# A change to a kernel

A Trainium2 kernel in raw Bass. Each change is traced through the code before it is run; then its result is given, and at the end why.

## The inputs

The reference program's inputs, by name, type and shape:

~~~text
x: float32 [128, 384, 14, 14]
L0_conv_qw: float32 [256, 384]
L0_conv_qb: float32 [256]
L0_conv_q_s: float32 [256]
L0_conv_q_t: float32 [256]
L0_conv_kw: float32 [256, 384]
L0_conv_kb: float32 [256]
L0_conv_k_s: float32 [256]
L0_conv_k_t: float32 [256]
L0_conv_vw: float32 [1024, 384]
L0_conv_vb: float32 [1024]
L0_conv_v_s: float32 [1024]
L0_conv_v_t: float32 [1024]
L0_conv_lvw: float32 [1024, 3, 3]
L0_conv_lvb: float32 [1024]
L0_conv_lv_s: float32 [1024]
L0_conv_lv_t: float32 [1024]
L0_conv_th1w: float32 [8, 8]
L0_conv_th1b: float32 [8]
L0_conv_th2w: float32 [8, 8]
L0_conv_th2b: float32 [8]
L0_conv_ab: float32 [8, 196]
L0_conv_pw: float32 [384, 1024]
L0_conv_pb: float32 [384]
L0_conv_p_s: float32 [384]
L0_conv_p_t: float32 [384]
~~~

## The kernel

This version passes the check below. Parts that the changes do not touch are left out, as marked.

~~~python
import numpy as np
import concourse.bass as bass
from concourse import mybir
from contextlib import ExitStack
BATCH, DIM, RES = 128, 384, 14
PIX = RES * RES
NH, KD, D = 8, 32, 128
DH = NH * D
GROUPS, GC = 32, DIM // 32
P = 128
PAIRS = BATCH // 2
CT = DIM // P
QT = NH * KD // P
VT = DH // P
COLS = 2 * PIX
HP = NH * RES
PITCH = RES + 1
HALF = RES // 2 * PITCH
HR = P // KD
VPAD = 32 * PITCH
ACC_ROWS = 2 * RES + 1
IMG = (RES + 1) * RES
ACC = ACC_ROWS * RES
WINDOW = (2 * RES - 1) * RES
BANK = 512
TAPS = [k for k in range(9) if k != 4]
SCALE = KD ** -0.5
EPS = 1e-5
NPAR = 3 * 12 + 3 * CT + 3 * VT + 9 * VT
def build(nc, A, out):
    f32, f32r = mybir.dt.float32, mybir.dt.float32r
    ALU, ACT = mybir.AluOpType, mybir.ActivationFunctionType
    MUL, ADD, SUB = ALU.mult, ALU.add, ALU.subtract
    with ExitStack() as ctx:
        def sb(name, shape, dt=f32):
            return ctx.enter_context(nc.sbuf_tensor(name, shape, dt))
        def over(name, shape, skip=0):
            with nc.sbuf_tensor(f"{name}_skip", [P, max(skip, 1)], f32) if skip else ExitStack():
                with nc.sbuf_tensor(name, shape, f32r) as tensor:
                    return tensor
        def sem(name):
            return ctx.enter_context(nc.semaphore(name))
        w_hi = sb("w_hi", [P, CT, 12 * P], f32r)
        w_lo = sb("w_lo", [P, CT, 12 * P], f32r)
        wp_hi = sb("wp_hi", [P, VT, DIM], f32r)
        wp_lo = sb("wp_lo", [P, VT, DIM], f32r)
        par = sb("par", [P, NPAR])
        th1 = sb("th1", [P, QT, NH])
        bias = sb("bias", [HP, WINDOW])
        kron2 = sb("kron2", [HP, NH, RES])
        ident = sb("ident", [P, P])
        g_sum = sb("g_sum", [P, GROUPS])
        g_bc = sb("g_bc", [GROUPS, P])
# ... lines 54 to 57 left out
        mv = sb("mv", [P, 2, 2])
        mean_sq = sb("mean_sq", [P, 2])
        gs = sb("gs", [GROUPS, 2, 2])
        g_msq = sb("g_msq", [GROUPS, 2])
        g_var = sb("g_var", [GROUPS, 2])
        g_val = sb("g_val", [GROUPS, 2, 2])
        ab = sb("ab", [P, 2, 2])
# ... lines 65 to 70 left out
        q_hi = over("q_hi", [P, 2 * RES, QT, HP])
# ... lines 72 to 79 left out
        o_lo = over("o_lo", [P, VT, COLS])
        stage_wp = sb("stage_wp", [P, VT * COLS])
        q_lo = over("q_lo", [P, 2 * RES, QT, HP], VT // 2 * ACC)
        shared = sb("shared", [P, VT * ACC + 4 * DH + CT * COLS])
        psA = ctx.enter_context(nc.psum_tensor("psA", [P, 2, BANK], f32))
        psL = ctx.enter_context(nc.psum_tensor("psL", [P, 2, BANK], f32))
        psM = ctx.enter_context(nc.psum_tensor("psM", [P, 2, BANK], f32))
        psP = ctx.enter_context(nc.psum_tensor("psP", [P, 2, BANK], f32))
        vt_at, res_at = VT * ACC, VT * ACC + 4 * DH
        acc = shared[:, 0:vt_at].rearrange("p (c n) -> p c n", c=VT)
        vt = shared[:, vt_at:res_at].rearrange("p (i j n) -> p i j n", i=2, j=2)
        res = shared[:, res_at:].rearrange("p (i k n) -> p i k n", i=2, k=CT)
        abx = shared[0:HP, vt_at:vt_at + WINDOW]
        kron1 = shared[0:HP, vt_at + WINDOW:vt_at + WINDOW + HP].rearrange("p (g i) -> p g i", g=NH)
# ... lines 94 to 97 left out
        def part(n, groups):
            v = par[:, at[0]:at[0] + n * groups]
            at[0] += n * groups
            return v.rearrange("p (a c) -> p a c", a=groups) if groups > 1 else v
# ... lines 102 to 104 left out
        taps = part(9, VT)
        th1r, th2r = small[:, 0:NH], small[:, NH:2 * NH]
        delta, th1b = small[:, 2 * NH:2 * NH + RES], small[:, 2 * NH + RES:2 * NH + RES + 1]
# ... lines 108 to 115 left out
        s_whi, s_wlo, s_wphi, s_wplo = sem("s_whi"), sem("s_wlo"), sem("s_wphi"), sem("s_wplo")
        s_ones, s_zero, s_biasmm = sem("s_ones"), sem("s_zero"), sem("s_biasmm")
        s_ready = sem("s_ready")
        s_v_mm, s_qk_mm, s_proj_mm = sem("s_v_mm"), sem("s_qk_mm"), sem("s_proj_mm")
        s_logit_mm, s_vt_mm = sem("s_logit_mm"), sem("s_vt_mm")
        s_mix_mm, s_av_mm = sem("s_mix_mm"), sem("s_av_mm")
        s_gsum_mm, s_gbc_mm = sem("s_gsum_mm"), sem("s_gbc_mm")
        s_v_sb, s_conv0, s_qk_sb, s_exp = sem("s_v_sb"), sem("s_conv0"), sem("s_qk_sb"), sem("s_exp")
        s_xhi, s_vt_sb, s_mix_sb, s_relu = sem("s_xhi"), sem("s_vt_sb"), sem("s_mix_sb"), sem("s_relu")
        s_conv, s_score, s_rinv = sem("s_conv"), sem("s_score"), sem("s_rinv")
        s_out, s_add, s_olo = sem("s_out"), sem("s_add"), sem("s_olo")
        s_bst, s_mv, s_msq, s_stat = sem("s_bst"), sem("s_mv"), sem("s_msq"), sem("s_stat")
        s_gs, s_gmsq, s_gvar = sem("s_gs"), sem("s_gmsq"), sem("s_gvar")
        s_gval, s_ab, s_xn = sem("s_gval"), sem("s_ab"), sem("s_xn")
        s_qhi_act, s_qhi_pool = sem("s_qhi_act"), sem("s_qhi_pool")
        s_qlo = sem("s_qlo")
        s_khi, s_klo = sem("s_khi"), sem("s_klo")
        s_res_free = sem("s_res_free")
        s_resb, s_rstd, s_xlo, s_mixw = sem("s_resb"), sem("s_rstd"), sem("s_xlo"), sem("s_mixw")
        block = ctx.enter_context(nc.Block())
        N_PAR_DMA = 7
        def keys(img, b):
            return probs[0:HP, img, b, :].rearrange("p (r w) -> p r w", w=PITCH)[:, :, 0:RES]
        def group(b):
            return b // 4
        def mixed(kt, g):
            return ((slice(None), slice(None), kt, slice(g * RES, (g + 1) * RES)),
                    q[:, kt, :].rearrange("p (b i) -> p b i", i=RES))
        POOL_HEADS = 5
        USES = [("vt", 0), ("mix", 0), ("vt", 1), ("mix", 1), ("vt", 2), ("mix", 2), ("vt", 3), ("mix", 3),
                ("mix", 4), ("mix", 5), ("mix", 6)]
        def logit_bank(n):
            return (psL if n % 4 < 2 else psM)[0:HP, n % 2, :]
        def mix_bank(use):
            return (psM if use % 4 < 2 else psL)[0:HALF, use % 2, :]
        def t_has_next(t):
            return not isinstance(t, int) or t < PAIRS - 1
        def wait_alone(eng, semaphore, value):
            eng.wait_ge(semaphore, value)
            eng.nop(nofuse=True)
        def rounds(eng, step):
            step(0, True, False)
            with eng.Fori(1, PAIRS - 1) as t:
                step(t, False, False)
            step(PAIRS - 1, False, True)
        @block.sync
        def _(sp):
            def load_x(t):
                sp.dma_start(xs[:, :, :, :].rearrange("p i k n -> p i (k n)"), x_pairs[t]).then_inc(s_x, 16)
            load_x(0)
            sp.dma_start(g_sum[:, :], A["g_sum"]).then_inc(s_gconst, 16)
            sp.dma_start(g_bc[:, :], A["g_bc"]).then_inc(s_gconst, 16)
            w_rows = A["wqkv"].rearrange("(p k) m -> k p m", p=P)
            for kt in range(CT):
                sp.dma_start(stage_w[:, kt, :], w_rows[kt]).then_inc(s_w[kt], 16)
            for dst, src in ((par[:, :], A["par"]), (th1[:, :, :], A["th1"]), (small[:, :], A["small"]),
                             (abx[:, :], A["abx"]), (ident[:, :], A["ident"]),
                             (mixw[HP:HP + 1, 0, :, :], A["th2b"]), (mixw[HP:HP + 1, 1, :, :], A["th2b"])):
                sp.dma_start(dst, src).then_inc(s_par, 16)
            sp.dma_start(stage_p, A["wp"].rearrange("(k p) m -> p k m", p=P)).then_inc(s_wp, 16)
            def residual(t):
                wait_alone(sp, s_logit_mm, 14 * PAIRS if isinstance(t, int) else 14 * (t + 1))
                sp.dma_start(res.rearrange("p i k n -> p i (k n)"), x_pairs[t - 1]).then_inc(s_res, 16)
            sp.nop(nofuse=True).then_inc(s_res_free, 1)
            def store(t):
                sp.wait_ge(s_out, 3 * t + 1)
                sp.dma_start(o_pairs[t - 1], res.rearrange("p i k n -> p i (k n)")).then_inc(s_store, 16)
                sp.wait_ge(s_store, 16 * t)
                sp.nop(nofuse=True).then_inc(s_res_free, 1)
            def step(t, first, last):
                if not last:
                    sp.wait_ge(s_xhi, t + 1)
                    sp.wait_ge(s_xlo, t + 1)
                    load_x(t + 1)
                if not first:
                    residual(t)
                    store(t)
            rounds(sp, step)
            residual(PAIRS)
            for m in range(CT):
                sp.wait_ge(s_out, 3 * (PAIRS - 1) + m + 2)
                sp.dma_start(o_tiles[PAIRS - 1, m], res[:, :, m, :]).then_inc(s_store, 16)
            sp.wait_ge(s_store, 16 * (PAIRS - 1 + CT))
        @block.tensor
        def _(pe):
            def split3(dst, wlo, whi, rlo, rhi, begin, end):
                for n, (w, r) in enumerate(((wlo, rhi), (whi, rlo), (whi, rhi))):
                    last = nc.tensor.matmul(dst, w, r, start=(begin and n == 0), stop=(end and n == 2))
                return last
            def qkv_tile(m, n):
                for c in range(CT):
                    col = slice(n * P, (n + 1) * P)
                    last = split3(psA[:, m % 2, 0:COLS], w_lo[:, c, col], w_hi[:, c, col],
                                  x_lo[:, :, c, :], x_hi[:, :, c, :], c == 0, c == CT - 1)
                return last
            def group_sums(p):
                pe.wait_ge(s_stat, p + 1)
                nc.tensor.matmul(psP[0:GROUPS, 1, 0:4], g_sum[:, :], mv[:, :, :].rearrange("p i s -> p (i s)"),
                                 start=True, stop=True).then_inc(s_gsum_mm, 1)
            def group_broadcast(p):
                pe.wait_ge(s_gval, p + 1)
                nc.tensor.matmul(psP[:, 1, 8:12], g_bc[:, :], g_val[:, :, :].rearrange("p i s -> p (i s)"),
                                 start=True, stop=True).then_inc(s_gbc_mm, 1)
            def project(t, m):
                if m == 0:
                    pe.wait_ge(s_out, 3 * (t - 1) + 1)
                elif m == 1:
                    pe.wait_ge(s_ab, t + 2 if t_has_next(t) else PAIRS)
                else:
                    pe.wait_ge(s_out, 3 * (t - 1) + 2)
                for c in range(VT):
                    if m == 0 and c % 2 == 0:
                        pe.wait_ge(s_olo, 8 * (t - 1) + 5 + c // 2)
                    col = slice(m * P, (m + 1) * P)
                    last = split3(psP[:, m % 2, 0:COLS], wp_lo[:, c, col], wp_hi[:, c, col],
                                  o_lo[:, c, :], o_hi[:, c, :], c == 0, c == VT - 1)
                last.then_inc(s_proj_mm, 1)
            pe.wait_ge(s_gconst, 32)
            group_sums(0)
            group_broadcast(0)
            def bias_table():
                pe.wait_ge(s_kron1, 1)
                nc.tensor.matmul(psP[0:HP, 0, 0:WINDOW], kron1[:, :, :].rearrange("p g i -> p (g i)"), abx[:, :],
                                 start=True, stop=True).then_inc(s_biasmm, 1)
            def step(t, first, last):
                if first:
# ... lines 242 to 255 left out
                    else:
                        pe.wait_ge(s_qk_sb, 4 * t + 3 + m)
                    qkv_tile(m, 4 + m).then_inc(s_v_mm, 1)
                if not last:
                    group_sums(t + 1)
                pe.wait_ge(s_klo, 2 * (t + 1))
                pe.wait_ge(s_qlo, 16 * (t + 1))
                for n in range(RES):
# ... lines 264 to 272 left out
                                        q_lo[:, img * RES + b, kt, :], q_hi[:, img * RES + b, kt, :],
                                        k_lo[:, kt, px], k_hi[:, kt, px], kt == 0, kt == QT - 1)
                    mm.then_inc(s_logit_mm, 1)
                    if n == 6 and not last:
                        group_broadcast(t + 1)
                if not first:
                    project(t, 0)
                def bank_free(use):
                    if use < 4:
                        pe.wait_ge(s_score, 28 * t + 22 + 2 * use)
                        return
                    i, (what, n) = (use - 4) // 11, USES[(use - 4) % 11]
                    if what == "vt":
                        pe.wait_ge(s_vt_sb, 8 * t + 4 * i + n + 1)
                    else:
                        pe.wait_ge(s_mix_sb, 14 * t + 7 * i + n + 1)
# ... lines 289 to 306 left out
                                                      mixw[0:HP + 1, img, 2 * n + b, :].rearrange("p (g i) -> p g i", g=NH),
                                                      start=True, stop=True)
                        mm.then_inc(s_mix_mm, 1)
                if not first:
                    project(t, 1)
                    project(t, 2)
                else:
                    pe.wait_ge(s_wplo, 1)
                for img in range(2):
                    pe.wait_ge(s_vt_sb, 8 * t + 4 * img + 4)
                    pe.wait_ge(s_mix_sb, 14 * t + 7 * img + 7)
                    for n in range(4):
                        u = 4 * img + n
                        if u < 2:
                            pe.wait_ge(s_v_sb, VT * t + 7 + u)
                        else:
                            pe.wait_ge(s_add, 8 * t + u - 1)
                        for e in range(2):
                            g = 2 * n + e
# ... lines 326 to 329 left out
                        mm.then_inc(s_av_mm, 1)
            rounds(pe, step)
            for m in range(CT):
                project(PAIRS, m)
        @block.scalar
        def _(act):
            def x_high(p):
                act.wait_ge(s_xn, 2 * (p + 1))
                nc.scalar.copy(x_hi[:, :, :, :], xs[:, :, :, :]).then_inc(s_xhi, 1)
            def weights_high(kt):
                act.wait_ge(s_w[kt], 16)
                nc.scalar.copy(w_hi[:, kt, :], stage_w[:, kt, :]).then_inc(s_whi, 1)
# ... lines 342 to 345 left out
            def conv_centre(t, c):
                act.wait_ge(s_v_sb, VT * t + c + 1)
                if c >= VT // 2:
                    act.wait_ge(s_logit_mm, 14 * t + 7)
                src = vpad[:, c, PITCH + 1:PITCH + 1 + ACC_ROWS * PITCH].rearrange("p (r w) -> p r w", w=PITCH)
                nc.scalar.activation(acc[:, c, :].rearrange("p (r w) -> p r w", w=RES), src[:, :, 0:RES],
                                     ACT.Identity, bias=l_t[:, c:c + 1], scale=taps[:, c, 4:5]).then_inc(s_conv0, 1)
            def relu(t, img, n):
                act.wait_ge(s_add, 8 * t + 4 * img + n + 1)
                nc.scalar.activation(o_hi[:, 2 * n:2 * n + 2, img * PIX:(img + 1) * PIX],
                                     acc[:, 2 * n:2 * n + 2, img * IMG:img * IMG + PIX], ACT.Relu).then_inc(s_relu, 1)
            act.wait_ge(s_ready, 1)
            def mixed_high(t, kt, g):
                act.wait_ge(s_qk_sb, 4 * t + kt + 1)
                dst, src = mixed(kt, g)
                nc.scalar.activation(q_hi[dst], src, ACT.Copy, scale=th1[:, kt, g:g + 1]).then_inc(s_qhi_act, 1)
            def key_high(t, kt):
                act.wait_ge(s_qk_sb, 4 * t + kt + 3)
                nc.scalar.copy(k_hi[:, kt, :], k[:, kt, :]).then_inc(s_khi, 1)
            def step(t, first, last):
                between_qk = {1: [(mixed_high, 0, 5)], 2: [(mixed_high, 0, 6)], 3: [(mixed_high, 0, 7)]}
                between_v = {0: [(mixed_high, 1, 5)], 1: [(conv_centre, 0), (mixed_high, 1, 6)],
                             2: [(conv_centre, 1)], 3: [(mixed_high, 1, 7), (key_high, 0)], 4: [(key_high, 1)],
                             5: [(conv_centre, 2)], 6: [(conv_centre, 3)]}
                for m in range(4):
                    act.wait_ge(s_qk_mm, 4 * t + m + 1)
                    if m == 0 and not first:
# ... lines 373 to 375 left out
                    dst = q[:, m, :] if m < 2 else k[:, m - 2, :]
                    nc.scalar.activation(dst, psA[:, m % 2, 0:COLS], ACT.Identity, bias=qkv_t[:, m:m + 1],
                                         scale=qkv_s[:, m:m + 1]).then_inc(s_qk_sb, 1)
                    if m == 1:
                        if first:
                            act.wait_ge(s_wlo, CT)
                        else:
# ... lines 383 to 401 left out
                if first:
                    act.wait_ge(s_wp, 16)
                    nc.scalar.copy(wp_hi[:, :, :], stage_p).then_inc(s_wphi, 1)
                CENTRES = {15: 4, 17: 5, 19: 6, 21: 7}
                if not first:
                    act.wait_ge(s_rinv, 2 * t)
                for n in range(2 * RES):
# ... lines 409 to 426 left out
                        act.wait_ge(s_mix_mm, 14 * t + 7 * img + n + 1)
                        src = mix_bank(use)[:, 0:4 * HP].rearrange("p (j g m) -> p j g m", j=2, g=NH)
                        nc.scalar.copy(attn[:, img, :, :, 2 * n * RES:(2 * n + 2) * RES], src).then_inc(s_mix_sb, 1)
                if not last:
                    act.wait_ge(s_v_mm, VT * (t + 1))
                    x_high(t + 1)
                if not first:
                    act.wait_ge(s_proj_mm, 3 * t)
                for img in range(2):
# ... lines 436 to 439 left out
        def _(dve):
            nc.vector.memset(mhalf[:, :], -0.5)
            def constants():
                dve.wait_ge(s_par, 16 * N_PAR_DMA)
                for dst, src, signal in ((kron2, th2r, s_kron2), (kron1, th1r, s_kron1)):
                    nc.vector.tensor_tensor(dst[:, :, :], src.unsqueeze(2).broadcast_to([HP, NH, RES]),
                                            delta.unsqueeze(1).broadcast_to([HP, NH, RES]), MUL).then_inc(signal, 1)
                nc.vector.tensor_tensor(qkv_b, qkv_b, qkv_s, MUL)
                nc.vector.tensor_tensor(p_b, p_b, p_s, MUL)
                nc.vector.tensor_tensor(l_b, l_b, l_s, MUL)
                nc.vector.tensor_scalar(th1[:, :, :], th1[:, :, :], SCALE, None, MUL)
                nc.vector.tensor_tensor(taps, taps, l_s.unsqueeze(2).broadcast_to([P, VT, 9]), MUL).then_inc(s_c, 1)
                dve.wait_ge(s_c, 1)
                nc.vector.tensor_tensor(qkv_t, qkv_t, qkv_b, ADD)
                nc.vector.tensor_tensor(p_t, p_t, p_b, ADD)
                nc.vector.tensor_tensor(l_t, l_t, l_b, ADD).then_inc(s_ready, 1)
# ... lines 456 to 469 left out
            def group_variance(p, n):
                if n == 0:
                    dve.wait_ge(s_gsum_mm, p + 1)
                    nc.vector.tensor_copy(gs[:, :, :].rearrange("p i s -> p (i s)"), psP[0:GROUPS, 1, 0:4]).then_inc(s_gs, 1)
                elif n == 1:
                    dve.wait_ge(s_gs, p + 1)
                    nc.vector.tensor_tensor(g_msq[:, :], gs[:, :, 0], gs[:, :, 0], MUL).then_inc(s_gmsq, 1)
                else:
                    dve.wait_ge(s_gmsq, p + 1)
                    nc.vector.scalar_tensor_tensor(g_var[:, :], gs[:, :, 1], EPS, g_msq[:, :], ADD, SUB).then_inc(s_gvar, 1)
            def group_values(p):
                dve.wait_ge(s_rstd, p + 1)
                nc.vector.scalar_tensor_tensor(g_val[0:GROUPS, :, 1], gs[:, :, 0], -1.0, g_val[0:GROUPS, :, 0],
                                               MUL, MUL).then_inc(s_gval, 1)
            def channel_values(p):
                dve.wait_ge(s_gbc_mm, p + 1)
                nc.vector.tensor_copy(ab[:, :, :].rearrange("p i s -> p (i s)"), psP[:, 1, 8:12]).then_inc(s_ab, 1)
            def weights_low(kt):
                dve.wait_ge(s_whi, kt + 1)
                nc.vector.tensor_tensor(w_lo[:, kt, :], stage_w[:, kt, :], w_hi[:, kt, :].bitcast(f32),
                                        SUB).then_inc(s_wlo, 1)
# ... lines 491 to 502 left out
                                    x_hi[:, :, :, :].bitcast(f32), SUB).then_inc(s_xlo, 1)
            constants()
            dve.wait_ge(s_biasmm, 1)
            nc.vector.tensor_scalar(bias[:, :], psP[0:HP, 0, 0:WINDOW], th1b, None, ADD).then_inc(s_out, 1)
            def conv(t, first, c0, n):
                tap, e = divmod(n, 2)
                c = c0 + e
                if tap == 0:
                    dve.wait_ge(s_conv0, VT * t + c + 1)
                else:
                    dve.wait_ge(s_conv, 64 * t + 8 * c0 + 2 * (tap - 1) + e + 1)
                dy, dx = divmod(TAPS[tap], 3)
                at_ = dy * PITCH + dx
                src = vpad[:, c, at_:at_ + ACC_ROWS * PITCH].rearrange("p (r w) -> p r w", w=PITCH)[:, :, 0:RES]
                a = acc[:, c, :].rearrange("p (r w) -> p r w", w=RES)
                nc.vector.scalar_tensor_tensor(a, src, taps[:, c, TAPS[tap]:TAPS[tap] + 1], a, MUL, ADD).then_inc(s_conv, 1)
            def project_out(t, m):
                dve.wait_ge(s_resb, 3 * (t - 1) + m + 1)
                dve.wait_ge(s_proj_mm, 3 * (t - 1) + m + 1)
                nc.vector.scalar_tensor_tensor(res[:, :, m, :], psP[:, m % 2, 0:COLS].rearrange("p (i n) -> p i n", i=2),
                                               p_s[:, m:m + 1], res[:, :, m, :], MUL, ADD).then_inc(s_out, 1)
            def step(t, first, last):
                todo = iter([(c, n) for c in range(0, VT, 2) for n in range(16)])
                def convs(count):
                    for _ in range(count):
                        nxt = next(todo, None)
                        if nxt:
                            conv(t, first, *nxt)
                if not last:
                    stats(t + 1)
                if not first:
                    dve.wait_ge(s_olo, 8 * t)
                    dve.wait_ge(s_av_mm, 8 * t)
                    dve.wait_ge(s_res_free, t)
                low_half = iter([(kt, g) for kt in range(QT) for g in range(NH)])
                def mixed_low(count):
                    for _ in range(count):
                        kt, g = next(low_half)
                        if g < POOL_HEADS:
                            dve.wait_ge(s_qhi_pool, 10 * t + 5 * kt + g + 1)
                        else:
                            dve.wait_ge(s_qhi_act, 6 * t + 3 * kt + g - POOL_HEADS + 1)
                        dst, src = mixed(kt, g)
                        nc.vector.scalar_tensor_tensor(q_lo[dst], src, th1[:, kt, g:g + 1], q_hi[dst].bitcast(f32),
                                                       MUL, SUB).then_inc(s_qlo, 1)
                mixed_low(14)
                convs(4)
                mixed_low(2)
                convs(8)
                if first:
                    dve.wait_ge(s_out, 1)
                    dve.wait_ge(s_ones, 1)
                else:
                    dve.wait_ge(s_mix_mm, 14 * t)
                for n in range(RES):
                    wait_alone(dve, s_logit_mm, 14 * t + n + 1)
# ... lines 559 to 564 left out
                            in1=bias[:, at_:at_ + PIX].rearrange("p (r w) -> p r w", w=RES),
                            scale=-1.0, scalar=3.4028234e38, op0=ADD, op1=ALU.min,
                            accum_out=nmax[:, img, b:b + 1]).then_inc(s_score, 1)
                    if n < 3 and not last:
                        group_variance(t + 1, n)
                    elif n == 4 and not last:
                        group_values(t + 1)
                    elif n == 8 and not last:
                        channel_values(t + 1)
                    elif n == 10:
                        dve.wait_ge(s_exp, 28 * t + 14)
                        if not first:
                            dve.wait_ge(s_mixw, 8 * t)
                        nc.vector.reciprocal(rinv[:, 0, :], rowsum[:, 0, :]).then_inc(s_rinv, 1)
                    convs(1)
                convs(6)
                dve.wait_ge(s_exp, 28 * t + 28)
                nc.vector.reciprocal(rinv[:, 1, :], rowsum[:, 1, :]).then_inc(s_rinv, 1)
                convs(12)
                if not first:
                    project_out(t, 0)
                convs(64)
                if not first:
                    project_out(t, 1)
                    project_out(t, 2)
                if first:
                    dve.wait_ge(s_wplo, 1)
                else:
                    dve.wait_ge(s_proj_mm, 3 * t)
                def low(u):
                    img, n = divmod(u, 4)
                    dve.wait_ge(s_relu, 8 * t + u + 1)
                    a = acc[:, 2 * n:2 * n + 2, img * IMG:img * IMG + PIX]
                    sl = (slice(None), slice(2 * n, 2 * n + 2), slice(img * PIX, (img + 1) * PIX))
                    nc.vector.scalar_tensor_tensor(o_lo[sl], a, 0.0, o_hi[sl].bitcast(f32), ALU.max, SUB).then_inc(s_olo, 1)
# ... lines 600 to 613 left out
        def _(pool):
            nc.gpsimd.memset(vpad[:, :, :], 0.0).then_inc(s_zero, 1)
            nc.gpsimd.memset(probs[:, :, :, :], 1.0).then_inc(s_ones, 1)
            def rstd(p):
                pool.wait_ge(s_gvar, p + 1)
                nc.gpsimd.tensor_tensor(g_val[0:GROUPS, :, 0], g_var[:, :], mhalf[:, :], ALU.pow).then_inc(s_rstd, 1)
            def normalise(p):
                wait_alone(pool, s_ab, p + 1)
                for i in range(2):
                    nc.gpsimd.tensor_scalar(xs[:, i, :, :], xs[:, i, :, :], ab[:, i, 0:1], ab[:, i, 1:2],
                                            MUL, ADD).then_inc(s_xn, 1)
            def x_low(p):
                pool.wait_ge(s_xhi, p + 1)
                nc.gpsimd.tensor_tensor(x_lo[:, :, :, :], xs[:, :, :, :],
                                        x_hi[:, :, :, :].bitcast(f32), SUB).then_inc(s_xlo, 1)
            def residual_bias(t):
                wait_alone(pool, s_res, 16 * t)
                for m in range(CT):
                    nc.gpsimd.tensor_scalar(res[:, :, m, :], res[:, :, m, :], p_t[:, m:m + 1], 1.0,
                                            ADD, MUL).then_inc(s_resb, 1)
            def mixing_weights(t, first, img):
                if not first:
                    pool.wait_ge(s_mix_mm, 14 * (t - 1) + 7 * (img + 1))
                pool.wait_ge(s_rinv, 2 * t + img + 1)
                for b0 in range(0, RES, 4):
                    nb = min(4, RES - b0)
                    k2 = kron2[:, :, :].rearrange("p g i -> p (g i)").unsqueeze(1).broadcast_to([HP, nb, HP])
                    nc.gpsimd.tensor_tensor(mixw[0:HP, img, b0:b0 + nb, :], k2,
                                            rinv[:, img, b0:b0 + nb].unsqueeze(2).broadcast_to([HP, nb, HP]),
                                            MUL).then_inc(s_mixw, 1)
# ... lines 644 to 646 left out
            pool.wait_ge(s_ready, 1)
            pool.wait_ge(s_wlo, CT)
            def step(t, first, last):
                if not first:
                    pool.wait_ge(s_av_mm, 8 * t)
                for kt in range(QT):
                    wait_alone(pool, s_qk_sb, 4 * t + kt + 1)
                    for g in range(POOL_HEADS):
                        dst, src = mixed(kt, g)
                        nc.gpsimd.tensor_scalar(q_hi[dst], src, th1[:, kt, g:g + 1], 1.0, MUL, MUL).then_inc(s_qhi_pool, 1)
                for kt in range(QT):
                    wait_alone(pool, s_khi, 2 * t + kt + 1)
                    nc.gpsimd.tensor_tensor(k_lo[:, kt, :], k[:, kt, :], k_hi[:, kt, :].bitcast(f32),
                                            SUB).then_inc(s_klo, 1)
                if not last:
                    rstd(t + 1)
                    normalise(t + 1)
                mixing_weights(t, first, 0)
                mixing_weights(t, first, 1)
                if first:
                    pool.wait_ge(s_wphi, 1)
                    nc.gpsimd.tensor_tensor(wp_lo[:, :, :], stage_p, wp_hi[:, :, :].bitcast(f32), SUB).then_inc(s_wplo, 1)
                else:
                    residual_bias(t)
                if not last:
                    pool.wait_ge(s_v_mm, VT * (t + 1))
                    x_low(t + 1)
            rounds(pool, step)
            residual_bias(PAIRS)
def kernel(**inputs):
    import concourse.bacc as bacc
    from concourse.bass_utils import run_bass_kernel_spmd
    a = {n.replace("L0_conv_", ""): np.asarray(v) for n, v in inputs.items()}
    def tiles(v):
        return v.reshape(-1, P).T
    def threes(v):
        return v.reshape(P, CT)
    def triple(f):
        return np.concatenate([tiles(a[f("q")]), tiles(a[f("k")]), tiles(a[f("v")])], axis=1)
    eye = np.eye(P, dtype=np.float32)
    member = (np.arange(P)[:, None] // (GC // CT) == np.arange(GROUPS)[None, :]).astype(np.float32)
    rows = np.abs(np.arange(2 * RES - 1) - (RES - 1))[None, :, None] * RES
    offs = rows + np.abs(np.arange(RES)[:, None, None] - np.arange(RES)[None, None, :])
    arrays = {
        "x": a["x"].reshape(BATCH, DIM, PIX),
        "wqkv": np.concatenate([a["qw"], a["kw"], a["vw"]], axis=0).T,
        "wp": a["pw"].T.reshape(DH, P, CT).transpose(0, 2, 1).reshape(DH, DIM),
        "par": np.concatenate([triple(lambda n: n + "b"), triple(lambda n: n + "_s"), triple(lambda n: n + "_t"),
                               threes(a["pb"]), threes(a["p_s"]), threes(a["p_t"]),
                               tiles(a["lvb"]), tiles(a["lv_s"]), tiles(a["lv_t"]),
                               a["lvw"].reshape(VT, P, 9).transpose(1, 0, 2).reshape(P, VT * 9)], axis=1),
        "th1": np.repeat(a["th1w"].T.reshape(QT, HR, NH), KD, axis=1).transpose(1, 0, 2),
        "ident": eye,
        "g_sum": member * np.float32(CT / GC),
        "g_bc": member.T,
        "small": np.concatenate([np.repeat(a["th1w"].T, RES, axis=0), np.repeat(a["th2w"].T, RES, axis=0),
                                 np.tile(np.eye(RES, dtype=np.float32), (NH, 1)),
                                 np.repeat(a["th1b"], RES)[:, None]], axis=1),
        "abx": a["ab"][:, offs].reshape(HP, WINDOW),
        "th2b": np.tile(np.repeat(a["th2b"], RES), RES).reshape(1, RES, HP),
    }
    nc = bacc.Bacc("TRN2", target_bir_lowering=False, num_devices=1, dynamic_dma_scratch_size=1024)
    feeds, aps = {}, {}
    for name, v in arrays.items():
        v = np.ascontiguousarray(v)
        feeds[f"in_{name}"] = v
        aps[name] = nc.dram_tensor(f"in_{name}", v.shape, mybir.dt.from_np(v.dtype), kind="ExternalInput").ap()
    out = nc.dram_tensor("out", (BATCH, DIM, PIX), mybir.dt.float32, kind="ExternalOutput").ap()
    build(nc, aps, out)
    r = run_bass_kernel_spmd(nc, [feeds], core_ids=[0])
    return r.results[0]["out"].reshape(BATCH, DIM, RES, RES)
~~~

## The check

Each version is built for the chip and then run in the instruction-level simulator with its race detector on. The run must end, and the outputs must be finite and agree with the reference within bounds. A version can fail by a data race, a semaphore race, a deadlock, NaN or inf, wrong values, a read of memory that it has not written, or a refusal by the build. The simulator fills memory that was never written with NaN and refuses most reads of bytes that still belong to an earlier tile.

## Change 1, to the kernel above

~~~diff
--- before.py
+++ after.py
@@ -26,6 +26,7 @@
 TAPS = [k for k in range(9) if k != 4]
 SCALE = KD ** -0.5
 EPS = 1e-5
+GAP = 2 * RES * QT * HP - VT // 2 * ACC - 4 * DH
 NPAR = 3 * 12 + 3 * CT + 3 * VT + 9 * VT
 def build(nc, A, out):
     f32, f32r = mybir.dt.float32, mybir.dt.float32r
@@ -80,14 +81,14 @@
         o_lo = over("o_lo", [P, VT, COLS])
         stage_wp = sb("stage_wp", [P, VT * COLS])
         q_lo = over("q_lo", [P, 2 * RES, QT, HP], VT // 2 * ACC)
-        shared = sb("shared", [P, VT * ACC + 4 * DH + CT * COLS])
+        shared = sb("shared", [P, VT * ACC + 4 * DH + GAP + CT * COLS])
         psA = ctx.enter_context(nc.psum_tensor("psA", [P, 2, BANK], f32))
         psL = ctx.enter_context(nc.psum_tensor("psL", [P, 2, BANK], f32))
         psM = ctx.enter_context(nc.psum_tensor("psM", [P, 2, BANK], f32))
-        psP = ctx.enter_context(nc.psum_tensor("psP", [P, 2, BANK], f32))
-        vt_at, res_at = VT * ACC, VT * ACC + 4 * DH
+        psC = ctx.enter_context(nc.psum_tensor("psC", [P, 2, BANK], f32))
+        vt_at, res_at = VT * ACC, VT * ACC + 4 * DH + GAP
         acc = shared[:, 0:vt_at].rearrange("p (c n) -> p c n", c=VT)
-        vt = shared[:, vt_at:res_at].rearrange("p (i j n) -> p i j n", i=2, j=2)
+        vt = shared[:, vt_at:vt_at + 4 * DH].rearrange("p (i j n) -> p i j n", i=2, j=2)
         res = shared[:, res_at:].rearrange("p (i k n) -> p i k n", i=2, k=CT)
         abx = shared[0:HP, vt_at:vt_at + WINDOW]
         kron1 = shared[0:HP, vt_at + WINDOW:vt_at + WINDOW + HP].rearrange("p (g i) -> p g i", g=NH)
@@ -127,10 +128,9 @@
         s_bst, s_mv, s_msq, s_stat = sem("s_bst"), sem("s_mv"), sem("s_msq"), sem("s_stat")
         s_gs, s_gmsq, s_gvar = sem("s_gs"), sem("s_gmsq"), sem("s_gvar")
         s_gval, s_ab, s_xn = sem("s_gval"), sem("s_ab"), sem("s_xn")
-        s_qhi_act, s_qhi_pool = sem("s_qhi_act"), sem("s_qhi_pool")
+        s_qhi = sem("s_qhi")
         s_qlo = sem("s_qlo")
         s_khi, s_klo = sem("s_khi"), sem("s_klo")
-        s_res_free = sem("s_res_free")
         s_resb, s_rstd, s_xlo, s_mixw = sem("s_resb"), sem("s_rstd"), sem("s_xlo"), sem("s_mixw")
         block = ctx.enter_context(nc.Block())
         N_PAR_DMA = 7
@@ -141,7 +141,6 @@
         def mixed(kt, g):
             return ((slice(None), slice(None), kt, slice(g * RES, (g + 1) * RES)),
                     q[:, kt, :].rearrange("p (b i) -> p b i", i=RES))
-        POOL_HEADS = 5
         USES = [("vt", 0), ("mix", 0), ("vt", 1), ("mix", 1), ("vt", 2), ("mix", 2), ("vt", 3), ("mix", 3),
                 ("mix", 4), ("mix", 5), ("mix", 6)]
         def logit_bank(n):
@@ -174,24 +173,20 @@
                 sp.dma_start(dst, src).then_inc(s_par, 16)
             sp.dma_start(stage_p, A["wp"].rearrange("(k p) m -> p k m", p=P)).then_inc(s_wp, 16)
             def residual(t):
-                wait_alone(sp, s_logit_mm, 14 * PAIRS if isinstance(t, int) else 14 * (t + 1))
                 sp.dma_start(res.rearrange("p i k n -> p i (k n)"), x_pairs[t - 1]).then_inc(s_res, 16)
-            sp.nop(nofuse=True).then_inc(s_res_free, 1)
             def store(t):
                 sp.wait_ge(s_out, 3 * t + 1)
                 sp.dma_start(o_pairs[t - 1], res.rearrange("p i k n -> p i (k n)")).then_inc(s_store, 16)
                 sp.wait_ge(s_store, 16 * t)
-                sp.nop(nofuse=True).then_inc(s_res_free, 1)
             def step(t, first, last):
                 if not last:
                     sp.wait_ge(s_xhi, t + 1)
                     sp.wait_ge(s_xlo, t + 1)
                     load_x(t + 1)
                 if not first:
-                    residual(t)
                     store(t)
+                residual(t + 1)
             rounds(sp, step)
-            residual(PAIRS)
             for m in range(CT):
                 sp.wait_ge(s_out, 3 * (PAIRS - 1) + m + 2)
                 sp.dma_start(o_tiles[PAIRS - 1, m], res[:, :, m, :]).then_inc(s_store, 16)
@@ -210,24 +205,24 @@
                 return last
             def group_sums(p):
                 pe.wait_ge(s_stat, p + 1)
-                nc.tensor.matmul(psP[0:GROUPS, 1, 0:4], g_sum[:, :], mv[:, :, :].rearrange("p i s -> p (i s)"),
+                nc.tensor.matmul(psA[0:GROUPS, 1, 0:4], g_sum[:, :], mv[:, :, :].rearrange("p i s -> p (i s)"),
                                  start=True, stop=True).then_inc(s_gsum_mm, 1)
             def group_broadcast(p):
                 pe.wait_ge(s_gval, p + 1)
-                nc.tensor.matmul(psP[:, 1, 8:12], g_bc[:, :], g_val[:, :, :].rearrange("p i s -> p (i s)"),
+                nc.tensor.matmul(psA[:, 1, 8:12], g_bc[:, :], g_val[:, :, :].rearrange("p i s -> p (i s)"),
                                  start=True, stop=True).then_inc(s_gbc_mm, 1)
-            def project(t, m):
+            def project(t, m, whole):
                 if m == 0:
-                    pe.wait_ge(s_out, 3 * (t - 1) + 1)
+                    pe.wait_ge(s_v_sb, VT * t + VT - 1) if whole else pe.wait_ge(s_add, 8 * t - 1)
                 elif m == 1:
-                    pe.wait_ge(s_ab, t + 2 if t_has_next(t) else PAIRS)
+                    pe.wait_ge(s_v_sb, VT * t + VT) if whole else pe.wait_ge(s_add, 8 * t)
                 else:
                     pe.wait_ge(s_out, 3 * (t - 1) + 2)
                 for c in range(VT):
                     if m == 0 and c % 2 == 0:
                         pe.wait_ge(s_olo, 8 * (t - 1) + 5 + c // 2)
                     col = slice(m * P, (m + 1) * P)
-                    last = split3(psP[:, m % 2, 0:COLS], wp_lo[:, c, col], wp_hi[:, c, col],
+                    last = split3(psA[:, m % 2, 0:COLS], wp_lo[:, c, col], wp_hi[:, c, col],
                                   o_lo[:, c, :], o_hi[:, c, :], c == 0, c == VT - 1)
                 last.then_inc(s_proj_mm, 1)
             pe.wait_ge(s_gconst, 32)
@@ -235,7 +230,7 @@
             group_broadcast(0)
             def bias_table():
                 pe.wait_ge(s_kron1, 1)
-                nc.tensor.matmul(psP[0:HP, 0, 0:WINDOW], kron1[:, :, :].rearrange("p g i -> p (g i)"), abx[:, :],
+                nc.tensor.matmul(psC[0:HP, 0, 0:WINDOW], kron1[:, :, :].rearrange("p g i -> p (g i)"), abx[:, :],
                                  start=True, stop=True).then_inc(s_biasmm, 1)
             def step(t, first, last):
                 if first:
@@ -256,8 +251,11 @@
                     else:
                         pe.wait_ge(s_qk_sb, 4 * t + 3 + m)
                     qkv_tile(m, 4 + m).then_inc(s_v_mm, 1)
-                if not last:
-                    group_sums(t + 1)
+                if first:
+                    pe.wait_ge(s_v_sb, VT)
+                else:
+                    for m in range(CT):
+                        project(t, m, True)
                 pe.wait_ge(s_klo, 2 * (t + 1))
                 pe.wait_ge(s_qlo, 16 * (t + 1))
                 for n in range(RES):
@@ -273,10 +271,12 @@
                                         q_lo[:, img * RES + b, kt, :], q_hi[:, img * RES + b, kt, :],
                                         k_lo[:, kt, px], k_hi[:, kt, px], kt == 0, kt == QT - 1)
                     mm.then_inc(s_logit_mm, 1)
-                    if n == 6 and not last:
+                    if n == 2 and not last:
+                        if not first:
+                            pe.wait_ge(s_out, 3 * (t - 1) + 3)
+                        group_sums(t + 1)
+                    elif n == 10 and not last:
                         group_broadcast(t + 1)
-                if not first:
-                    project(t, 0)
                 def bank_free(use):
                     if use < 4:
                         pe.wait_ge(s_score, 28 * t + 22 + 2 * use)
@@ -307,19 +307,18 @@
                                                       mixw[0:HP + 1, img, 2 * n + b, :].rearrange("p (g i) -> p g i", g=NH),
                                                       start=True, stop=True)
                         mm.then_inc(s_mix_mm, 1)
-                if not first:
-                    project(t, 1)
-                    project(t, 2)
+                if first:
+                    pe.wait_ge(s_wplo, 1)
                 else:
-                    pe.wait_ge(s_wplo, 1)
+                    pe.wait_ge(s_out, 3 * t + 1)
+                if not last:
+                    pe.wait_ge(s_ab, t + 2)
                 for img in range(2):
                     pe.wait_ge(s_vt_sb, 8 * t + 4 * img + 4)
                     pe.wait_ge(s_mix_sb, 14 * t + 7 * img + 7)
                     for n in range(4):
                         u = 4 * img + n
-                        if u < 2:
-                            pe.wait_ge(s_v_sb, VT * t + 7 + u)
-                        else:
+                        if u >= 2:
                             pe.wait_ge(s_add, 8 * t + u - 1)
                         for e in range(2):
                             g = 2 * n + e
@@ -330,7 +329,7 @@
                         mm.then_inc(s_av_mm, 1)
             rounds(pe, step)
             for m in range(CT):
-                project(PAIRS, m)
+                project(PAIRS, m, False)
         @block.scalar
         def _(act):
             def x_high(p):
@@ -346,7 +345,7 @@
             def conv_centre(t, c):
                 act.wait_ge(s_v_sb, VT * t + c + 1)
                 if c >= VT // 2:
-                    act.wait_ge(s_logit_mm, 14 * t + 7)
+                    act.wait_ge(s_logit_mm, 14 * t + c - 3)
                 src = vpad[:, c, PITCH + 1:PITCH + 1 + ACC_ROWS * PITCH].rearrange("p (r w) -> p r w", w=PITCH)
                 nc.scalar.activation(acc[:, c, :].rearrange("p (r w) -> p r w", w=RES), src[:, :, 0:RES],
                                      ACT.Identity, bias=l_t[:, c:c + 1], scale=taps[:, c, 4:5]).then_inc(s_conv0, 1)
@@ -358,15 +357,16 @@
             def mixed_high(t, kt, g):
                 act.wait_ge(s_qk_sb, 4 * t + kt + 1)
                 dst, src = mixed(kt, g)
-                nc.scalar.activation(q_hi[dst], src, ACT.Copy, scale=th1[:, kt, g:g + 1]).then_inc(s_qhi_act, 1)
+                nc.scalar.activation(q_hi[dst], src, ACT.Copy, scale=th1[:, kt, g:g + 1]).then_inc(s_qhi, 1)
             def key_high(t, kt):
                 act.wait_ge(s_qk_sb, 4 * t + kt + 3)
                 nc.scalar.copy(k_hi[:, kt, :], k[:, kt, :]).then_inc(s_khi, 1)
             def step(t, first, last):
-                between_qk = {1: [(mixed_high, 0, 5)], 2: [(mixed_high, 0, 6)], 3: [(mixed_high, 0, 7)]}
-                between_v = {0: [(mixed_high, 1, 5)], 1: [(conv_centre, 0), (mixed_high, 1, 6)],
-                             2: [(conv_centre, 1)], 3: [(mixed_high, 1, 7), (key_high, 0)], 4: [(key_high, 1)],
-                             5: [(conv_centre, 2)], 6: [(conv_centre, 3)]}
+                between_qk = {m: [(mixed_high, 0, 2 * m), (mixed_high, 0, 2 * m + 1)] for m in range(4)}
+                between_v = {0: [(key_high, 0)], 1: [(key_high, 1), (conv_centre, 0)], 2: [(conv_centre, 1)],
+                             3: [(mixed_high, 1, 0), (mixed_high, 1, 1)], 4: [(mixed_high, 1, 2), (mixed_high, 1, 3)],
+                             5: [(mixed_high, 1, 4), (mixed_high, 1, 5)], 6: [(mixed_high, 1, 6), (mixed_high, 1, 7)],
+                             7: [(conv_centre, 2), (conv_centre, 3)]}
                 for m in range(4):
                     act.wait_ge(s_qk_mm, 4 * t + m + 1)
                     if m == 0 and not first:
@@ -376,7 +376,7 @@
                     dst = q[:, m, :] if m < 2 else k[:, m - 2, :]
                     nc.scalar.activation(dst, psA[:, m % 2, 0:COLS], ACT.Identity, bias=qkv_t[:, m:m + 1],
                                          scale=qkv_s[:, m:m + 1]).then_inc(s_qk_sb, 1)
-                    if m == 1:
+                    if m == 0:
                         if first:
                             act.wait_ge(s_wlo, CT)
                         else:
@@ -402,7 +402,7 @@
                 if first:
                     act.wait_ge(s_wp, 16)
                     nc.scalar.copy(wp_hi[:, :, :], stage_p).then_inc(s_wphi, 1)
-                CENTRES = {15: 4, 17: 5, 19: 6, 21: 7}
+                CENTRES = {1: 4, 3: 5, 9: 6, 11: 7}
                 if not first:
                     act.wait_ge(s_rinv, 2 * t)
                 for n in range(2 * RES):
@@ -427,9 +427,9 @@
                         act.wait_ge(s_mix_mm, 14 * t + 7 * img + n + 1)
                         src = mix_bank(use)[:, 0:4 * HP].rearrange("p (j g m) -> p j g m", j=2, g=NH)
                         nc.scalar.copy(attn[:, img, :, :, 2 * n * RES:(2 * n + 2) * RES], src).then_inc(s_mix_sb, 1)
-                if not last:
-                    act.wait_ge(s_v_mm, VT * (t + 1))
-                    x_high(t + 1)
+                    if use == 16 and not last:
+                        act.wait_ge(s_v_mm, VT * (t + 1))
+                        x_high(t + 1)
                 if not first:
                     act.wait_ge(s_proj_mm, 3 * t)
                 for img in range(2):
@@ -470,7 +470,7 @@
             def group_variance(p, n):
                 if n == 0:
                     dve.wait_ge(s_gsum_mm, p + 1)
-                    nc.vector.tensor_copy(gs[:, :, :].rearrange("p i s -> p (i s)"), psP[0:GROUPS, 1, 0:4]).then_inc(s_gs, 1)
+                    nc.vector.tensor_copy(gs[:, :, :].rearrange("p i s -> p (i s)"), psA[0:GROUPS, 1, 0:4]).then_inc(s_gs, 1)
                 elif n == 1:
                     dve.wait_ge(s_gs, p + 1)
                     nc.vector.tensor_tensor(g_msq[:, :], gs[:, :, 0], gs[:, :, 0], MUL).then_inc(s_gmsq, 1)
@@ -483,7 +483,7 @@
                                                MUL, MUL).then_inc(s_gval, 1)
             def channel_values(p):
                 dve.wait_ge(s_gbc_mm, p + 1)
-                nc.vector.tensor_copy(ab[:, :, :].rearrange("p i s -> p (i s)"), psP[:, 1, 8:12]).then_inc(s_ab, 1)
+                nc.vector.tensor_copy(ab[:, :, :].rearrange("p i s -> p (i s)"), psA[:, 1, 8:12]).then_inc(s_ab, 1)
             def weights_low(kt):
                 dve.wait_ge(s_whi, kt + 1)
                 nc.vector.tensor_tensor(w_lo[:, kt, :], stage_w[:, kt, :], w_hi[:, kt, :].bitcast(f32),
@@ -503,23 +503,25 @@
                                     x_hi[:, :, :, :].bitcast(f32), SUB).then_inc(s_xlo, 1)
             constants()
             dve.wait_ge(s_biasmm, 1)
-            nc.vector.tensor_scalar(bias[:, :], psP[0:HP, 0, 0:WINDOW], th1b, None, ADD).then_inc(s_out, 1)
+            nc.vector.tensor_scalar(bias[:, :], psC[0:HP, 0, 0:WINDOW], th1b, None, ADD).then_inc(s_out, 1)
             def conv(t, first, c0, n):
                 tap, e = divmod(n, 2)
                 c = c0 + e
                 if tap == 0:
                     dve.wait_ge(s_conv0, VT * t + c + 1)
-                else:
+                if tap or c0 or not first:
                     dve.wait_ge(s_conv, 64 * t + 8 * c0 + 2 * (tap - 1) + e + 1)
                 dy, dx = divmod(TAPS[tap], 3)
                 at_ = dy * PITCH + dx
                 src = vpad[:, c, at_:at_ + ACC_ROWS * PITCH].rearrange("p (r w) -> p r w", w=PITCH)[:, :, 0:RES]
                 a = acc[:, c, :].rearrange("p (r w) -> p r w", w=RES)
-                nc.vector.scalar_tensor_tensor(a, src, taps[:, c, TAPS[tap]:TAPS[tap] + 1], a, MUL, ADD).then_inc(s_conv, 1)
+                sums = psC[:, e, 0:ACC].rearrange("p (r w) -> p r w", w=RES)
+                nc.vector.scalar_tensor_tensor(a if tap == 7 else sums, src, taps[:, c, TAPS[tap]:TAPS[tap] + 1],
+                                               a if tap == 0 else sums, MUL, ADD).then_inc(s_conv, 1)
             def project_out(t, m):
                 dve.wait_ge(s_resb, 3 * (t - 1) + m + 1)
                 dve.wait_ge(s_proj_mm, 3 * (t - 1) + m + 1)
-                nc.vector.scalar_tensor_tensor(res[:, :, m, :], psP[:, m % 2, 0:COLS].rearrange("p (i n) -> p i n", i=2),
+                nc.vector.scalar_tensor_tensor(res[:, :, m, :], psA[:, m % 2, 0:COLS].rearrange("p (i n) -> p i n", i=2),
                                                p_s[:, m:m + 1], res[:, :, m, :], MUL, ADD).then_inc(s_out, 1)
             def step(t, first, last):
                 todo = iter([(c, n) for c in range(0, VT, 2) for n in range(16)])
@@ -533,26 +535,30 @@
                 if not first:
                     dve.wait_ge(s_olo, 8 * t)
                     dve.wait_ge(s_av_mm, 8 * t)
-                    dve.wait_ge(s_res_free, t)
                 low_half = iter([(kt, g) for kt in range(QT) for g in range(NH)])
                 def mixed_low(count):
                     for _ in range(count):
                         kt, g = next(low_half)
-                        if g < POOL_HEADS:
-                            dve.wait_ge(s_qhi_pool, 10 * t + 5 * kt + g + 1)
-                        else:
-                            dve.wait_ge(s_qhi_act, 6 * t + 3 * kt + g - POOL_HEADS + 1)
+                        dve.wait_ge(s_qhi, 16 * t + 8 * kt + g + 1)
                         dst, src = mixed(kt, g)
                         nc.vector.scalar_tensor_tensor(q_lo[dst], src, th1[:, kt, g:g + 1], q_hi[dst].bitcast(f32),
                                                        MUL, SUB).then_inc(s_qlo, 1)
-                mixed_low(14)
-                convs(4)
-                mixed_low(2)
-                convs(8)
                 if first:
                     dve.wait_ge(s_out, 1)
                     dve.wait_ge(s_ones, 1)
-                else:
+                mixed_low(8)
+                convs(6)
+                for _ in range(8):
+                    mixed_low(1)
+                    convs(1)
+                convs(7)
+                if not first:
+                    project_out(t, 0)
+                convs(8)
+                if not first:
+                    project_out(t, 1)
+                convs(3)
+                if not first:
                     dve.wait_ge(s_mix_mm, 14 * t)
                 for n in range(RES):
                     wait_alone(dve, s_logit_mm, 14 * t + n + 1)
@@ -565,28 +571,25 @@
                             in1=bias[:, at_:at_ + PIX].rearrange("p (r w) -> p r w", w=RES),
                             scale=-1.0, scalar=3.4028234e38, op0=ADD, op1=ALU.min,
                             accum_out=nmax[:, img, b:b + 1]).then_inc(s_score, 1)
-                    if n < 3 and not last:
-                        group_variance(t + 1, n)
-                    elif n == 4 and not last:
+                    if n == 0 and not first:
+                        project_out(t, 2)
+                    elif 3 <= n < 6 and not last:
+                        group_variance(t + 1, n - 3)
+                    elif n == 8 and not last:
                         group_values(t + 1)
-                    elif n == 8 and not last:
+                    elif n == 12 and not last:
                         channel_values(t + 1)
                     elif n == 10:
                         dve.wait_ge(s_exp, 28 * t + 14)
                         if not first:
                             dve.wait_ge(s_mixw, 8 * t)
                         nc.vector.reciprocal(rinv[:, 0, :], rowsum[:, 0, :]).then_inc(s_rinv, 1)
-                    convs(1)
-                convs(6)
+                    if n:
+                        convs(1)
+                convs(3)
                 dve.wait_ge(s_exp, 28 * t + 28)
                 nc.vector.reciprocal(rinv[:, 1, :], rowsum[:, 1, :]).then_inc(s_rinv, 1)
-                convs(12)
-                if not first:
-                    project_out(t, 0)
                 convs(64)
-                if not first:
-                    project_out(t, 1)
-                    project_out(t, 2)
                 if first:
                     dve.wait_ge(s_wplo, 1)
                 else:
@@ -647,13 +650,6 @@
             pool.wait_ge(s_ready, 1)
             pool.wait_ge(s_wlo, CT)
             def step(t, first, last):
-                if not first:
-                    pool.wait_ge(s_av_mm, 8 * t)
-                for kt in range(QT):
-                    wait_alone(pool, s_qk_sb, 4 * t + kt + 1)
-                    for g in range(POOL_HEADS):
-                        dst, src = mixed(kt, g)
-                        nc.gpsimd.tensor_scalar(q_hi[dst], src, th1[:, kt, g:g + 1], 1.0, MUL, MUL).then_inc(s_qhi_pool, 1)
                 for kt in range(QT):
                     wait_alone(pool, s_khi, 2 * t + kt + 1)
                     nc.gpsimd.tensor_tensor(k_lo[:, kt, :], k[:, kt, :], k_hi[:, kt, :].bitcast(f32),
@@ -666,13 +662,11 @@
                 if first:
                     pool.wait_ge(s_wphi, 1)
                     nc.gpsimd.tensor_tensor(wp_lo[:, :, :], stage_p, wp_hi[:, :, :].bitcast(f32), SUB).then_inc(s_wplo, 1)
-                else:
-                    residual_bias(t)
                 if not last:
                     pool.wait_ge(s_v_mm, VT * (t + 1))
                     x_low(t + 1)
+                residual_bias(t + 1)
             rounds(pool, step)
-            residual_bias(PAIRS)
 def kernel(**inputs):
     import concourse.bacc as bacc
     from concourse.bass_utils import run_bass_kernel_spmd
~~~

### Trace

1. Hunks in order.
 - GAP: 2·14·2·112 − 4·406 − 4096 = 6272 − 1624 − 4096 = 552 floats. It enters `shared` and `res_at`; `vt` keeps its place.
 - `psP` becomes `psC`, so PSUM stays at four two-bank tensors, 8 banks.
 - `s_qhi` replaces `s_qhi_act` and `s_qhi_pool`; `s_res_free` and `POOL_HEADS` go.
 - Sync: `residual(t + 1)` follows `store(t)`, without its logit wait.
 - Tensor: group sums, broadcast and projection move to `psA`, the bias table to `psC`. Projections come before the logits, group work at n = 2 and 10, and the waits before the attention products change.
 - Scalar: it writes all q_hi heads, with new centre times, `c - 3`, and `x_high` at `use == 16`.
 - Vector: conv sums live in `psC`, and the order is new.
 - Pool: no q_hi work and no `s_av_mm` wait; `residual_bias(t + 1)` ends the step.

2. Layout. Does q_lo still touch `res`? q_lo starts 1624 floats into the bytes of `shared` and ends at 1624 + 6272 = 7896. `res_at` is 3248 + 4096 + 552 = 7896. The skip of 6496 bytes is 203 × 32, so a 32-byte round-up leaves it exact. `res` is now separate from q_lo, which answers the removed logit wait and `s_res_free`. Growth is 2208 bytes per partition; with the allocations partly left out no total can be formed.

3. Residual stream. Trip 0 loads x_pairs[0] after `s_xhi`/`s_xlo` ≥ 1. Trip 5: `store(5)` waits `s_out` 16, stores, waits `s_store` 80, then `residual(6)` loads x_pairs[5]. `s_out` is 1 for the bias plus 3 per pair, so 16 means five pairs finished, and the add precedes the overwrite. The last trip loads x_pairs[63]; the tail waits 3·63 + m + 2 = 191 + m, matching 1 + 189 + m + 1. Pool's `residual_bias(t + 1)` waits `s_res` 16(t + 1), and `project_out(t, m)` needs `s_resb` 3(t − 1) + m + 1, supplied in the step before. Only one load is in flight on `s_res`. No cycle: the store depends on project_out of the same step, whose Pool work is a step older.

4. psA bank 1 at the start. Could qkv tile 1 overwrite the pair-0 broadcast before it is read? qkv consumes x_hi, x_hi comes after `s_xn`, and that comes after `s_ab`, the copy out of psA. The qkv wait line itself is left out, but the tile needs x_hi as input.

5. psA in a middle step, t = 5. V tiles 6 and 7 sit in banks 0 and 1. `project(5,0)` waits `s_v_sb` 47, `project(5,1)` waits 48; both cover the Scalar evacuation. `project(5,2)` reuses bank 0 and waits `s_out` 14 = 1 + 12 + 1, project_out 0. `group_sums(6)` uses bank 1 and waits `s_out` 15, project_out 1. For t = 0, `s_v_sb` ≥ 8 covers bank 1. PE writes of project 2 in bank 0 can run beside Vector reads of bank 1: the Trainium skill's PSUM page says different banks run clean.

6. Attention products. Their target is left out, but the old `s_v_sb` wait for u < 2 indicates psA bank u % 2. Is bank 0 free? `pe.wait_ge(s_out, 3 * t + 1)` means project_out 2 has read it. Is bank 1? `pe.wait_ge(s_ab, t + 2)` covers gs and ab, since both copies run before that increment; in the last step project_out 1 precedes `s_out` 3t + 1. In step 0 `s_v_sb` 8 was met before the logits. The tail projections wait `s_add` 511 and 512, the adds of u = 6 and 7, which agrees.

7. Centres against q_lo. acc c ≥ 4 shares bytes with q_lo, whose blocks are 224 floats. c = 4 covers q_lo 0–405, blocks 0–1; c = 5 ends at 811, block 3; c = 6 at 1217, block 5; c = 7 at 1623, block 7. Logit group n appears to read blocks 2n and 2n + 1 (14 increments for 28 scores, and 14 exps finish image 0 by n = 10). The waits c − 3 = 1, 2, 3, 4 release blocks 0–1, 0–3, 0–5, 0–7. Exactly enough, given that order; the loop header is left out.

8. Convolution in psC. For tap 0 the wait is 64t + 8c0 + e − 1. With t = 0, c0 = 2: e = 0 waits 15, the previous pair's last use of sums bank 0; e = 1 waits 16. At t = 1, c0 = 0: 63 and 64. For c0 = 0, t = 0 there is no previous conv; the bias read of psC is closed by `dve.wait_ge(s_out, 1)`, moved ahead of the first conv. Tap 1 waits its own tap 0. Tap 0 reads acc and writes PSUM, taps 1–6 stay there, tap 7 writes acc. 406 floats fit a 512-float bank; each instruction has at most one PSUM tensor input and fp32 output, which the PSUM page allows.

9. Vector order and deadlock. Conv counts: 6 + 8 + 7 = 21, then 8, then 3: 32, channels 0–3, whose centres come by `between_v[7]`. The loop adds 13 for n = 1..13, then 3: pair 4–5 done. At n = 1 the conv needs centre 4, given after exp 1, fed by the scores of n = 0. At n = 2 it needs centre 5, after exp 3, fed by n = 1. The remaining 16 need centres at exps 9 and 11. project_out 0 needs no logit, so PE reaches project 2.

10. Group chain. group_sums after logit n = 2, variance at n = 3–5, Pool rstd, values at n = 8, broadcast after logit 10, copy at n = 12. Vector at n = 8 needs logit 9, already issued before PE stops at the broadcast. At n = 10 the exp wait needs scores through n = 6. Pool reaches rstd after k_lo, which the logits need anyway. No loop.

11. q_hi by Scalar alone. Order is kt 0 heads 0–7, then kt 1, so `16 * t + 8 * kt + g + 1` counts one engine's increments. The guard on the overlapped bytes moves from m = 1 to m = 0, ahead of the first mixed_high; its first-step branch is `act.wait_ge(s_wlo, CT)`, the other branch is left out. Pool's removed `s_av_mm` went with its q_hi writes; k_lo remains ordered by `s_khi`, itself after the previous exps and hence logits.

12. `x_high` at use 16 waits V matmuls and normalise. Pool normalises before mixing weights, and the mixing before use 16 needs those weights, so it is not circular. The qkv matmuls' reads of x_hi are covered by `s_v_mm`.

13. Weighing. No fault emerged. The riskiest new access is the early acc centre write over q_lo bytes, closed by `act.wait_ge(s_logit_mm, 14 * t + c - 3)`. Residual doubt rests on space and left-out lines. The forecast is that the version will pass.

Verdict before the run: it passes the check (chance of passing: 85 in 100).

### Result

The version passed the check. It also gave the right result on a Trainium2 chip.

## Why change 1 passed

A near version failed with a data race:

~~~text
RaceCondition: Single-core race (core 0)
WRITE(psC) without proper synchronization with prior op READ(psC) which is DVE instruction #69, but this WRITE is only synchronized with DVE instructions through #68.
Prior Instruction I-2854 : DVE TensorScalarPtr wait:S[s_conv]>=13 out=[dt.float32@shared_set:[[9072, 128], [1, 406]]] in=[dt.float32@vpad_set+32:[[3840, 128], [15, 29], [1, 14]], dt.float32@par_set+77:[[141, 128], [1, 1]], dt.float32@psC_set:[[1024, 128], [1, 406]]] op0=AluOpType.mult reverse0=False op1=AluOpType.add reverse1=False apply_transpose=False is_tensor_scalar_addr=False is_scalar_tensor_tensor=True is_tensor_tensor_scan=False negate_second_output=False  update:S[s_conv]++1
[cut]
~~~

From that version to this one:

~~~diff
--- before.py
+++ after.py
@@ -346,5 +346,5 @@
                 act.wait_ge(s_v_sb, VT * t + c + 1)
                 if c >= VT // 2:
-                    act.wait_ge(s_logit_mm, 14 * t + c - 2)
+                    act.wait_ge(s_logit_mm, 14 * t + c - 3)
                 src = vpad[:, c, PITCH + 1:PITCH + 1 + ACC_ROWS * PITCH].rearrange("p (r w) -> p r w", w=PITCH)
                 nc.scalar.activation(acc[:, c, :].rearrange("p (r w) -> p r w", w=RES), src[:, :, 0:RES],
@@ -403,5 +403,5 @@
                     act.wait_ge(s_wp, 16)
                     nc.scalar.copy(wp_hi[:, :, :], stage_p).then_inc(s_wphi, 1)
-                CENTRES = {3: 4, 5: 5, 13: 6, 15: 7}
+                CENTRES = {1: 4, 3: 5, 9: 6, 11: 7}
                 if not first:
                     act.wait_ge(s_rinv, 2 * t)
@@ -510,5 +510,5 @@
                 if tap == 0:
                     dve.wait_ge(s_conv0, VT * t + c + 1)
-                else:
+                if tap or c0 or not first:
                     dve.wait_ge(s_conv, 64 * t + 8 * c0 + 2 * (tap - 1) + e + 1)
                 dy, dx = divmod(TAPS[tap], 3)
@@ -585,5 +585,6 @@
                             dve.wait_ge(s_mixw, 8 * t)
                         nc.vector.reciprocal(rinv[:, 0, :], rowsum[:, 0, :]).then_inc(s_rinv, 1)
-                    convs(1)
+                    if n:
+                        convs(1)
                 convs(3)
                 dve.wait_ge(s_exp, 28 * t + 28)
~~~

The easiest place to break is the reuse of the two `psC` banks, `sums = psC[:, e, 0:ACC]`, by every channel pair. `tap == 0` overwrites a bank that `tap == 7` of the previous pair reads. The line that keeps it right is `if tap or c0 or not first:`, which lets tap 0 reach the `s_conv` wait.

The near version had `else:` there, so tap 0 waited only for `s_conv0`. Its message names the reader: a TensorScalarPtr that waits `s_conv` 13, reads `psC` and writes `shared`. With t = 0, c0 = 0, tap = 7, e = 0 the wait is 2·6 + 0 + 1 = 13. The unsynchronized write is likely tap 0 of c0 = 2, e = 0. It now waits 8·2 − 2 + 0 + 1 = 15, exactly the increment of that reader. Coverage "through #68" fits a last observed count of 14, one short of #69.

The rule comes from the message: the checker wants a wait or an explicit drain between a Vector read and a later Vector write of the same bytes, even though both are on one engine. The skill page measures stale same-engine reads after writes, not this write after a read. In the kernel before the change the taps accumulated in `acc[:, c, :]`, separate for each channel, so no bank was reused.

The trace in hindsight. Step 8 decided it: it derives the tap-0 wait as 64t + 8c0 + e − 1, gets 15 and 16 for c0 = 2, 63 and 64 for the next trip, and closes the first trip by `dve.wait_ge(s_out, 1)`. Recounted, these hold.



Steps 4, 6, 7 and 11 rested on left-out lines: the qkv wait, the bank of the attention products, the logit loop header and the guard after `m == 0`. The simulator pass settles for the checker the space doubt of step 2, the deadlock questions of steps 9 and 10 and those left-out orders. The chip run gave the right result as well.

To carry over. When per-channel sums move into a buffer that later channels reuse, check that the first write of each reuse waits on the last reader's increment, on the same engine too, and compute that count for the first trip, the next pair and the next loop trip.
